# A change to a kernel

A Trainium2 kernel in Tile for eight cores. Each change is traced through the code before it is run; then its result is given, and at the end why.

## The inputs

From the reference program:

~~~python
kernel_name = 'mk_flamingo_gated_d2_seqx_r4_d7c4d1'
~~~

The reference program's inputs, by name, type and shape, before any split over the cores:

~~~text
x: bfloat16 [4, 1024, 256]
ctx_768: bfloat16 [4, 77, 192]
g_xattn: bfloat16 [2]
g_ffn: bfloat16 [2]
L0_xattn_Wq: bfloat16 [256, 256]
L0_xattn_bq: bfloat16 [256]
L0_xattn_Wk: bfloat16 [192, 256]
L0_xattn_bk: bfloat16 [256]
L0_xattn_Wv: bfloat16 [192, 256]
L0_xattn_bv: bfloat16 [256]
L0_ffn_gate_w: bfloat16 [8, 256]
L0_ffn_w1: bfloat16 [8, 512, 256]
L0_ffn_w2: bfloat16 [8, 256, 512]
L0_ffn_w3: bfloat16 [8, 512, 256]
L1_xattn_Wq: bfloat16 [256, 1024]
L1_xattn_Wk: bfloat16 [192, 1024]
L1_xattn_Wv: bfloat16 [192, 1024]
L1_xattn_Wo: bfloat16 [1024, 256]
L1_xattn_bo: bfloat16 [256]
L1_ffn_gate_w: bfloat16 [8, 256]
L1_ffn_w_gate: bfloat16 [8, 1024, 256]
L1_ffn_w_up: bfloat16 [8, 1024, 256]
L1_ffn_w_down: bfloat16 [8, 256, 1024]
~~~

## The kernel

This version passes the check below. Parts that the changes do not touch are left out, as marked.

~~~python
import contextlib
from concourse import bass, mybir
from concourse.kernels.custom_comms.operand import DstId, remote_transfer
from concourse.libnrt import PhysicalAddress, get_dma_mask_from_physical, logical_to_physical_core_id
BF = mybir.dt.bfloat16
F32 = mybir.dt.float32
ALU = mybir.AluOpType
ACTF = mybir.ActivationFunctionType
AX = mybir.AxisListType
GROUP = [list(range(8))]
P = 128
NT = 4
D = 256
LK = 77
HEADS = 16
LEVELS = 5
T = 32
JT = 10
ND = 7
NB = 8 + ND
JL = HEADS * LK - 9 * 128
EPS = 1e-5
def input_shard_spec():
    b = ("core_a", "core_b")
    return {
        "x": (b, "hbm", None),
        "ctx_768": (b, None, None),
        "L1_ffn_w_gate": ("hbm", None, None),
        "L1_ffn_w_up": ("hbm", None, None),
        "L1_ffn_w_down": ("hbm", None, None),
    }
def _route(arm, rank):
    lg = arm.logical
    src = logical_to_physical_core_id(lg, arm.node_id_4, trn_type="TRN2")
    dst = logical_to_physical_core_id(lg - lg % 8 + rank, arm.node_id_4, trn_type="TRN2")
    pa = PhysicalAddress.from_phys(dst)
    mask = get_dma_mask_from_physical(src, dst)
    return DstId(rid=pa.rid, pnc=pa.pnc), [e for e in range(16) if mask >> e & 1]
def _mask(engines):
    return sum(1 << e for e in engines)
def kernel(tc, ins, outs):
    nc = tc.nc
    V, A, G, PE = nc.vector, nc.scalar, nc.gpsimd, nc.tensor
    def full(k):
        t = ins[k]
        return t[tuple(slice(None) for _ in t.shape)]
# ... lines 47 to 54 left out
    ):
        def psA():
            return pa_pool.tile([P, 2, 512], F32, name="psa")
        def psB(dtype=F32):
            return pb_pool.tile([P, 512 if dtype == F32 else 1024], dtype, name="psb", tag="psb")
        bqk = cp.tile([1, 2, D], BF, name="bqk")
        ident = cp.tile([P, P], BF, name="ident")
        identf = cp.tile([P, P], F32, name="identf")
# ... lines 63 to 69 left out
        xb = ap.tile([P, NT, D], BF, name="xb")
        nc.sync.dma_start(out=xb[:], in_=full("x").flatten_outer_dims().rearrange("(n p) d -> p n d", p=P))
        ctx = ap.tile([LK, 192], BF, name="ctx")
        A.dma_start(out=ctx[:], in_=full("ctx_768").flatten_outer_dims())
        def load_c(k, n, eng):
            t = wp.tile([P, 2, n], BF, name=k, tag="wl" if n == 1024 else k, bufs=4 if n == 1024 else 1)
            eng.dma_start(out=t[:96, :, :], in_=ins[k][:, :].rearrange("(c p) h -> p c h", p=96))
            return t
        wk0 = load_c("L0_xattn_Wk", 256, A)
        wq0T = wp.tile([P, 2, D], BF, name="wq0T")
        nc.sync.dma_start_transpose(out=wq0T[:], in_=full("L0_xattn_Wq"))
        xT = ap.tile([P, 2, 512], BF, name="xT")
        nc.sync.dma_start_transpose(out=xT[:], in_=full("x").flatten_outer_dims())
        wv0 = load_c("L0_xattn_Wv", 256, A)
        bv = cp.tile([1, D], BF, name="bv")
        G.dma_start(out=bv[:], in_=full("L0_xattn_bv").unsqueeze(0))
        gin = cp.tile([P, 4], BF, name="gin")
        G.dma_start(out=gin[:, 0:2], in_=full("g_xattn").partition_broadcast(P))
        G.dma_start(out=gin[:, 2:4], in_=full("g_ffn").partition_broadcast(P))
        gws = cp.tile([8, 2, D], BF, name="gws")
        G.dma_start(out=gws[:, 0, :], in_=full("L0_ffn_gate_w"))
        G.dma_start(out=gws[:, 1, :], in_=full("L1_ffn_gate_w"))
        bo = cp.tile([1, D], BF, name="bo")
        G.dma_start(out=bo[:], in_=full("L1_xattn_bo").unsqueeze(0))
        def wbuf(shape, name):
            return bp.tile(shape, BF, name=name, tag="wbuf")
        wk1 = load_c("L1_xattn_Wk", 1024, nc.sync)
        wv1 = load_c("L1_xattn_Wv", 1024, nc.sync)
        wq1T = wp.tile([P, 8, D], BF, name="wq1T", tag="wl", bufs=4)
        nc.sync.dma_start_transpose(out=wq1T[:], in_=full("L1_xattn_Wq"))
        wo1 = wp.tile([P, 8, D], BF, name="wo1", tag="wl", bufs=4)
# ... lines 101 to 104 left out
        ys_d = nc.dram_tensor("ys_scratch", [NB * P, D], BF)
        ysv = ys_d[:, :].rearrange("(b p) d -> p b d", p=P)
# ... lines 107 to 109 left out
        ones = cp.tile([P, P], BF, name="ones")
        V.memset(ones[:], 1.0)
        tri = cp.tile([P, P], BF, name="tri")
        G.affine_select(out=tri[:], in_=ones[:], compare_op=ALU.is_gt, fill=0.0,
                        base=0, pattern=[[1, P]], channel_multiplier=-1)
        iota256 = cp.tile([P, D], F32, name="iota256")
        G.iota(iota256[:], pattern=[[1, D]], base=0, channel_multiplier=0, allow_small_or_imprecise_dtypes=True)
        iob = cp.tile([P, D], BF, name="iob")
        V.tensor_copy(out=iob[:], in_=iota256[:])
        jcol = cp.tile([P, 1], F32, name="jcol")
        pcol = cp.tile([P, 1], F32, name="pcol")
        G.iota(pcol[:], pattern=[[0, 1]], base=0, channel_multiplier=1, allow_small_or_imprecise_dtypes=True)
        sel4 = cp.tile([P, 4], F32, name="sel4")
# ... lines 123 to 125 left out
        blk = cp.tile([P, P], BF, name="blk")
        G.memset(blk[:], 0.0)
        jg = cp.tile([P, 1], F32, name="jg")
# ... lines 129 to 132 left out
        V.tensor_tensor(out=jcol[:], in0=pcol[:], in1=jg[:], op=ALU.subtract)
        onef = cp.tile([P, P], F32, name="onef")
        V.memset(onef[:], 1.0)
        tg = cp.tile([P, 4], F32, name="tg")
        A.activation(out=tg[:], in_=gin[:], func=ACTF.Exp, scale=2.0)
        V.tensor_scalar(out=tg[:], in0=tg[:], scalar1=1.0, scalar2=None, op0=ALU.add)
        V.reciprocal(out=tg[:], in_=tg[:])
        V.tensor_scalar(out=tg[:], in0=tg[:], scalar1=-2.0, scalar2=1.0, op0=ALU.mult, op1=ALU.add)
        pari = cp.tile([P, 2], F32, name="pari")
# ... lines 142 to 144 left out
        qm = cp.tile([P, 2, P], BF, name="qm")
        for k in range(2):
            V.tensor_scalar(out=qm[:, k, :], in0=ones[:], scalar1=pari[:, k:k + 1], scalar2=None, op0=ALU.mult)
        selT = cp.tile([P, HEADS * LK], BF, name="selT")
        hsel = cp.tile([P, JT, HEADS], BF, name="hsel")
# ... lines 150 to 155 left out
        triI = cp.tile([8, 8], BF, name="triI")
        tri8 = cp.tile([8, 8], BF, name="tri8")
        V.tensor_scalar(out=tri8[:], in0=tri[:8, :8], scalar1=128.0, scalar2=None, op0=ALU.mult)
        V.tensor_tensor(out=triI[:], in0=tri[:8, :8], in1=ident[:8, :8], op=ALU.add)
        thr3 = cp.tile([8, 3], F32, name="thr3")
        V.tensor_scalar(out=thr3[:], in0=iota256[:8, 1:4], scalar1=128.0, scalar2=None, op0=ALU.mult)
        dbase = cp.tile([P, 8 + ND], F32, name="dbase")
        V.tensor_scalar(out=dbase[:, 8:8 + ND], in0=iota256[:, 0:ND], scalar1=-128.0, scalar2=-1023.0, op0=ALU.mult, op1=ALU.add)
        V.tensor_scalar(out=dbase[:, 0:8], in0=iota256[:, 0:8], scalar1=-128.0, scalar2=896.0, op0=ALU.mult, op1=ALU.add)
        iob1 = cp.tile([P, P], BF, name="iob1")
        V.tensor_scalar(out=iob1[:], in0=iota256[:, 0:P], scalar1=1.0, scalar2=None, op0=ALU.add)
        ones1 = cp.tile([P, 1], F32, name="ones1")
        V.memset(ones1[:], 1.0)
        mhalf = cp.tile([P, 1], F32, name="mhalf")
        V.memset(mhalf[:], -0.5)
        epsc = cp.tile([P, 1], F32, name="epsc")
        V.memset(epsc[:], EPS)
        def ln_stats(src, tiles, after=None, out=None):
            n = len(tiles)
            st = kp.tile([P, n, 6], F32, name=f"bnst{n}")
            mv = kp.tile([P, n, 2], F32, name=f"bnmv{n}", bufs=4)
            rs = out if out is not None else kp.tile([P, n], F32, name=f"rstd{n}", bufs=4)[:]
            for k, i in enumerate(tiles):
                V.bn_stats(out=st[:, k, :], in_=src[:, i, :])
                V.bn_aggr(out=mv[:, k, :], in_=st[:, k, :])
            with tc.issue_after(after.ins) if after is not None else contextlib.nullcontext():
                A.activation(out=rs, in_=mv[:, :, 1], func=ACTF.Ln, bias=epsc[:])
            A.activation(out=rs, in_=rs, func=ACTF.Exp, scale=-0.5)
            return mv, rs
        def ln_apply(src, i, mv, rs, k, out):
            V.tensor_scalar(out=out, in0=src[:, i, :], scalar1=mv[:, k, 0:1], scalar2=rs[:, k:k + 1],
                            op0=ALU.subtract, op1=ALU.mult)
        dum = cp.tile([P, 1], F32, name="dum")
        A.preload_act_table_set("natural_log_exp_and_others")
        ctxT = ap.tile([P, 2, LK], BF, name="ctxT")
# ... lines 191 to 194 left out
        CK = ((0, 96), (1, 96))
        wmean = kp.tile([P, 2], F32, name="wmean")
        wc = ap.tile([P, 2, D], F32, name="wc")
        wcc = [ap.tile([P, 2, D], BF, name=f"wcc{k}") for k in range(2)]
        wj = kp.tile([P, D], BF, name="wj", bufs=1)
# ... lines 200 to 202 left out
        V.tensor_scalar(out=wmean[:], in0=wmean[:], scalar1=-1.0 / D, scalar2=None, op0=ALU.mult)
# ... lines 204 to 213 left out
        khl = ap.tile([P, 2, 2, LK], BF, name="khl")
        pkv = pk[:, 0:256].rearrange("p (t k) -> p t k", t=2)[:, :, 0:LK]
        V.tensor_copy(out=khl[:, 0], in_=pkv)
        V.tensor_tensor(out=khl[:, 1], in0=pkv, in1=khl[:, 0], op=ALU.subtract)
        pbq = psB()
        for ht in range(2):
            PE.matmul(pbq[:, ht * 128:(ht + 1) * 128], lhsT=bqk[0:1, 0, ht * 128:(ht + 1) * 128], rhs=ones[0:1, :],
                      start=True, stop=True)
        bqr = ap.tile([P, 2, P], BF, name="bqr")
        A.copy(out=bqr[:].rearrange("p t k -> p (t k)"), in_=pbq[:, 0:256])
        pb = psB()
        n = 0
# ... lines 226 to 229 left out
        bbc = ap.tile([P, LK], F32, name="bbc")
        V.tensor_copy(out=bbc[:], in_=pb[:, 0:LK])
        pA = psB()
        for dt in range(2):
            n = 0
            for ht in range(2):
                for w, hl in ((0, 0), (1, 0), (0, 1)):
                    pa_i = PE.matmul(pA[:, dt * 128:dt * 128 + LK], lhsT=wcc[w][:, ht, dt * 128:(dt + 1) * 128],
                              rhs=khl[:, hl, ht, :], start=n == 0, stop=n == 5)
                    n += 1
        Ac = ap.tile([P, 2, LK], F32, name="Ac")
        pAv = pA[:, 0:256].rearrange("p (t k) -> p t k", t=2)[:, :, 0:LK]
        A.copy(out=Ac[:], in_=pAv)
        Ahl = ap.tile([P, 2, 2, LK], BF, name="Ahl")
        V.tensor_copy(out=Ahl[:, 0], in_=pAv)
        ahl_i = V.tensor_tensor(out=Ahl[:, 1], in0=Ac[:], in1=Ahl[:, 0], op=ALU.subtract)
        pv = psB()
        for c, n in CK:
            with tc.issue_after(pa_i.ins):
                PE.matmul(pv[:LK, 0:D], lhsT=ctxT[:n, c, :], rhs=wv0[:n, c, :], start=c == 0, stop=False)
        PE.matmul(pv[:LK, 0:D], lhsT=ones[0:1, 0:LK], rhs=bv[0:1, :], start=False, stop=True)
        vf = ap.tile([LK, D], F32, name="vf")
        A.copy(out=vf[:], in_=pv[:LK, 0:D])
        mv0, rstd0 = ln_stats(xb, range(NT), ctx_i)
        pS = psB()
        lg = ap.tile([P, NT, LK], F32, name="lg")
        nmx = kp.tile([P, NT], F32, name="nmx")
        ex = ap.tile([P, NT, LK], F32, name="ex")
        sm = kp.tile([P, NT], F32, name="sm")
        rs = kp.tile([P, NT], F32, name="rs")
        eT = ap.tile([LK, 512], F32, name="eT")
        acc = ap.tile([P, NT, D], F32, name="acc")
        for i in range(NT):
            n = 0
            for dt in range(2):
                for hl in range(2):
                    PE.matmul(pS[:, i * 128:i * 128 + LK], lhsT=xT[:, dt, i * 128:(i + 1) * 128],
                              rhs=Ahl[:, hl, dt, :], start=n == 0, stop=n == 3)
                    n += 1
            V.scalar_tensor_tensor(out=lg[:, i, :], in0=pS[:, i * 128:i * 128 + LK], scalar=rstd0[:, i:i + 1],
                                   in1=bbc[:], op0=ALU.mult, op1=ALU.add)
            V.tensor_reduce(out=nmx[:, i:i + 1], in_=lg[:, i, :], axis=AX.X, op=ALU.max, negate=True)
            A.activation(out=ex[:, i, :], in_=lg[:, i, :], func=ACTF.Exp, bias=nmx[:, i:i + 1], accum_out=sm[:, i:i + 1])
        gwT = cp.tile([P, 2, 2, 8], F32, name="gwT")
        gwb = cp.tile([P, 2, 2, 8], BF, name="gwb")
        pt = psB(BF)
        for l in range(2):
            for dt in range(2):
                PE.transpose(out=pt[:, (l * 2 + dt) * 8:(l * 2 + dt + 1) * 8], in_=gws[:, l, dt * 128:(dt + 1) * 128],
                             identity=ident[:8, :8])
        V.tensor_copy(out=gwb[:].rearrange("p l t e -> p (l t e)"), in_=pt[:, 0:32])
        pm = psB()
# ... lines 282 to 284 left out
        for l in range(2):
            V.scalar_tensor_tensor(out=gwT[:, l], in0=pm[:, l * 8:(l + 1) * 8].unsqueeze(1).to_broadcast([P, 2, 8]),
                                   scalar=-1.0 / D, in1=gwb[:, l], op0=ALU.mult, op1=ALU.add)
        def gate_raw(pg, i, l, p=None):
            p = psB() if p is None else p
            for dt in range(2):
                PE.transpose(out=p[:, dt * 128:(dt + 1) * 128], in_=acc[:, i, dt * 128:(dt + 1) * 128], identity=identf[:])
            aT = kp.tile([P, 2, 128], F32, name="accT", bufs=3)
            A.copy(out=aT[:].rearrange("p t k -> p (t k)"), in_=p[:, 0:256])
            for dt in range(2):
                PE.matmul(pg[:, i * 8:(i + 1) * 8], lhsT=aT[:, dt, :], rhs=gwT[:, l, dt, :], start=dt == 0, stop=dt == 1)
        xnh = ap.tile([P, NT, D], BF, name="xnh", tag="xh", bufs=1)
        r0 = ap.tile([P, NT], F32, name="r0")
        pe_ = psB()
        for i in range(NT):
            ts = slice(i * 128, (i + 1) * 128)
            PE.transpose(out=pe_[:LK, ts], in_=ex[:, i, :], identity=identf[:])
            A.copy(out=eT[:, ts], in_=pe_[:LK, ts])
            V.reciprocal(out=rs[:, i:i + 1], in_=sm[:, i:i + 1])
            V.tensor_tensor(out=rs[:, i:i + 1], in0=rs[:, i:i + 1], in1=tg[:, 0:1], op=ALU.mult)
        for i in range(NT):
            if i % 2 == 0:
                po2 = psA()
                pg = psB() if i == 0 else pg
            po = po2[:, i % 2, 0:D]
            PE.matmul(po, lhsT=eT[:, i * 128:(i + 1) * 128], rhs=vf[:], start=True, stop=True)
            V.scalar_tensor_tensor(out=acc[:, i, :], in0=po, scalar=rs[:, i:i + 1], in1=xb[:, i, :],
                                   op0=ALU.mult, op1=ALU.add)
            gate_raw(pg, i, 0, po2[:, i % 2, 256:512])
            mv, _ = ln_stats(acc, (i,), out=r0[:, i:i + 1])
            xnh_i = V.tensor_scalar(out=xnh[:, i, :], in0=acc[:, i, :], scalar1=mv[:, 0, 0:1], scalar2=r0[:, i:i + 1],
                                    op0=ALU.subtract, op1=ALU.mult)
        wt = ap.tile([P, 2, NT], F32, name="wt")
        posu = ap.tile([P, NT, 2], mybir.dt.uint32, name="posu")
        val = ap.tile([P, NT, NB + 1], F32, name="val")
        eid = ap.tile([1, ND], mybir.dt.int32, name="eid")
        A.activation(out=dum[:], in_=r0[:, 3:4], func=ACTF.Silu)
        def route():
            gl = ap.tile([P, NT, 8], F32, name="gl")
            V.tensor_tensor(out=gl[:], in0=pg[:, 0:32].rearrange("p (n e) -> p n e", e=8),
                            in1=r0[:].unsqueeze(2).to_broadcast([P, NT, 8]), op=ALU.mult)
            m8 = ap.tile([P, NT, 8], F32, name="m8")
            i8 = ap.tile([P, NT, 8], mybir.dt.uint32, name="i8")
# ... lines 328 to 330 left out
            i8f = ap.tile([P, NT, 2], F32, name="i8f")
            V.tensor_copy(out=i8f[:], in_=i8[:, :, 0:2])
            oh = ap.tile([P, NT, 2, 8], BF, name="oh")
            V.tensor_tensor(out=oh[:], in0=iob[:, 0:8].unsqueeze(1).unsqueeze(1).to_broadcast([P, NT, 2, 8]),
                            in1=i8f[:].unsqueeze(3).to_broadcast([P, NT, 2, 8]), op=ALU.is_equal)
            m = ap.tile([P, NT, 8], BF, name="m")
            V.tensor_tensor(out=m[:], in0=oh[:, :, 0, :], in1=oh[:, :, 1, :], op=ALU.add)
            mf = m[:].rearrange("p n e -> p (n e)")
            pp = psB()
            PE.matmul(pp[:, 0:32], lhsT=tri[:], rhs=mf, start=True, stop=False)
            for s in range(1, NT):
                PE.matmul(pp[:, s * 8:32], lhsT=ones[:], rhs=mf[:, 0:32 - s * 8], start=False, stop=s == NT - 1)
            ppv = pp[:, 0:32].rearrange("p (n e) -> p n e", e=8)
            V.scalar_tensor_tensor(out=val[:, :, 0:8], in0=ppv, scalar=1.0, in1=m[:], op0=ALU.add, op1=ALU.mult)
            yield
            pc = psB()
            for i in range(NT):
                PE.matmul(pc[:8, 0:1], lhsT=m[:, i, :], rhs=ones[:, 0:1], start=i == 0, stop=i == NT - 1)
            nj = kp.tile([8, 3], F32, name="nj", bufs=1)
            nbf = kp.tile([8, 1], F32, name="nbf", bufs=1)
            V.tensor_scalar(out=nj[:], in0=thr3[:], scalar1=pc[:8, 0:1], scalar2=None, op0=ALU.is_lt, op1=ALU.add,
                            accum_out=nbf[:])
            nbb = ap.tile([8, P], BF, name="nbb")
            V.tensor_scalar(out=nbb[:], in0=ones[:8, :], scalar1=nbf[:], scalar2=None, op0=ALU.mult)
            PE.matmul(pc[:, 32:40], lhsT=nbb[:], rhs=tri8[:], start=True, stop=True)
            dl = kp.tile([P, 8], F32, name="dl", bufs=1)
            V.tensor_tensor(out=dl[:], in0=pc[:, 32:40], in1=dbase[:, 0:8], op=ALU.add)
            sh = kp.tile([P, NT, 8], F32, name="sh", bufs=1)
# ... lines 359 to 361 left out
            ps4 = kp.tile([P, NT, 2, 8], F32, name="ps4", bufs=1)
            V.tensor_tensor(out=ps4[:], in0=sh[:].unsqueeze(2).to_broadcast([P, NT, 2, 8]), in1=oh[:], op=ALU.mult)
            psr = kp.tile([P, NT, 2], F32, name="psr", bufs=1)
            V.tensor_reduce(out=psr[:], in_=ps4[:], axis=AX.X, op=ALU.add)
            posf = kp.tile([P, NT, 2], F32, name="posf", bufs=1)
            V.scalar_tensor_tensor(out=posf[:], in0=i8f[:], scalar=128.0, in1=psr[:], op0=ALU.mult, op1=ALU.add)
            V.tensor_copy(out=posu[:], in_=posf[:])
            u = kp.tile([P, 2 * NT, ND], F32, name="u", bufs=1)
            w = kp.tile([P, 2 * NT, ND], F32, name="w", bufs=1)
# ... lines 371 to 377 left out
            cmp = kp.tile([8, ND], BF, name="cmp", bufs=1)
# ... lines 379 to 381 left out
            d12 = kp.tile([P, NT], F32, name="d12")
# ... lines 383 to 388 left out
        kT1 = ap.tile([P, 8, LK], BF, name="kT1")
        vT1 = ap.tile([P, 8, LK], BF, name="vT1")
        A1 = ap.tile([P, 2, HEADS, LK], BF, name="A1")
        vo_d = nc.dram_tensor("vo_scratch", [HEADS, LK, D], BF)
        vo77p = [kp.tile([LK, 8, D], BF, name=f"vo77{q}", tag="aT", bufs=2) for q in range(2)]
        vo77 = [vo77p[q // 2][:, 4 * (q % 2):4 * (q % 2) + 4, :] for q in range(4)]
        vo = ap.tile([P, JT, D], BF, name="vo")
        G.memset(vo[64:128, 9, :], 0.0)
        vflat = vo_d[:, :, :].rearrange("h k d -> (h k) d")
        def pre_kv(wsrc, dst):
            p = psA()
            for it in range(8):
                for c, n in CK:
                    PE.matmul(p[:, it // 4, (it % 4) * 128:(it % 4) * 128 + LK], lhsT=wsrc[:n, c, it * 128:(it + 1) * 128],
                              rhs=ctxT[:n, c, :], start=c == 0, stop=c == 1)
            A.copy(out=dst[:], in_=p[:].rearrange("p b (t k) -> p (b t) k", t=4)[:, :, 0:LK])
        def pre_a1(dt, q):
            for par in range(2):
                p = psB()
                for t in range(2):
                    hh = q * 4 + t * 2 + par
                    lo = par * 64
                    PE.matmul(p[:, t * 128:t * 128 + LK], lhsT=wq1T[lo:lo + 64, hh // 2, dt * 128:(dt + 1) * 128],
                              rhs=kT1[lo:lo + 64, hh // 2, :], start=True, stop=True)
                A.mul(out=A1[:, dt, :, :].rearrange("p (q t r) k -> p q r t k", q=4, t=2)[:, q, par],
                      in_=p[:, 0:256].rearrange("p (t k) -> p t k", t=2)[:, :, 0:LK], mul=0.125)
        def pre_vo(q, wide=False):
            p = psA() if wide else None
            for par in range(2):
                b = p[:, par, :] if wide else psB()[:]
                for t in range(2):
                    hh = q * 4 + t * 2 + par
                    lo = par * 64
                    PE.matmul(b[:LK, t * D:(t + 1) * D], lhsT=vT1[lo:lo + 64, hh // 2, :], rhs=wo1[lo:lo + 64, hh // 2, :],
                              start=True, stop=True)
                if not wide:
                    A.copy(out=vo77[q].rearrange("k (t r) d -> k r t d", t=2)[:, par],
                           in_=b[:LK, :].rearrange("p (t d) -> p t d", t=2))
            if wide:
                A.copy(out=vo77[q].rearrange("k (t r) d -> k r t d", t=2), in_=p[:LK].rearrange("p r (t d) -> p r t d", t=2))
            nc.sync.dma_start(out=vo_d[q * 4:(q + 1) * 4, :, :].rearrange("h k d -> k h d"), in_=vo77[q])
            if q == 3:
                nc.sync.dma_start(out=vo[:, 0:9, :], in_=vflat[0:1152, :].rearrange("(t p) d -> p t d", p=P))
                nc.sync.dma_start(out=vo[:JL, 9, :], in_=vflat[1152:1232, :])
                nc.sync.dma_start(out=vo[JL:JL + 1, 9, :], in_=bo[:])
        pieces = [lambda t=t, q=q: pre_a1(t, q) for t in range(2) for q in range(4)]
        xn2 = ap.tile([P, NT, D], BF, name="xn2", tag="xh", bufs=1)
        xn2T = ap.tile([P, 2, 512], BF, name="xn2T", tag="x2T", bufs=1)
        def ln2(i, after=None):
            st = kp.tile([P, 6], F32, name="st2")
            mv = kp.tile([P, 2], F32, name="mv2", bufs=4)
            rstd = kp.tile([P, 1], F32, name="rstd2", bufs=4)
            V.bn_stats(out=st[:], in_=acc[:, i, :])
            V.bn_aggr(out=mv[:], in_=st[:])
            with tc.issue_after(after.ins):
                A.activation(out=rstd[:], in_=mv[:, 1:2], func=ACTF.Ln, bias=epsc[:])
            A.activation(out=rstd[:], in_=rstd[:], func=ACTF.Exp, scale=-0.5)
            V.tensor_scalar(out=xn2[:, i, :], in0=acc[:, i, :], scalar1=mv[:, 0:1], scalar2=rstd[:],
                            op0=ALU.subtract, op1=ALU.mult)
        pre_kv(wk1, kT1)
        pre_kv(wv1, vT1)
        steps = route()
        next(steps)
        y_d = nc.dram_tensor("y_scratch", [8 * P, D], BF)
        ydv = y_d[:, :].rearrange("(t p) d -> p t d", p=P)
        zt = cp.tile([P, D], BF, name="zt")
        G.memset(zt[:], 0.0)
        nc.sync.dma_start(out=ydv, in_=zt[:].unsqueeze(1).to_broadcast([P, 8, D]))
        ysb = kp.tile([P, 8, D], BF, name="ysb", tag="t4", bufs=4)
        hb = kp.tile([P, 4, 4, P], BF, name="hb", tag="t4", bufs=4)
        ohb = kp.tile([P, 2, 2, NT, P], BF, name="ohb", tag="t4", bufs=4)
        xsT = ap.tile([P, 2, 2, 2, P], BF, name="xsT", tag="xnT", bufs=1)
        def pick(q):
            n = min(2, NB - 2 * q)
            for i in range(NT):
                for k in range(n):
                    V.tensor_scalar(out=ohb[:, q % 2, k, i, :], in0=iob1[:], scalar1=val[:, i, 2 * q + k:2 * q + k + 1],
                                    scalar2=None, op0=ALU.is_equal)
            p = psB()
            for dt in range(2):
                for i in range(NT):
                    PE.matmul(p[:, dt * D:dt * D + n * 128].rearrange("p (k r) -> p k r", k=n),
                              lhsT=xnh[:, i, dt * 128:(dt + 1) * 128], rhs=ohb[:, q % 2, 0:n, i, :],
                              start=i == 0, stop=i == NT - 1)
            A.copy(out=xsT[:, q % 2, :, 0:n, :].rearrange("p t k r -> p t (k r)"),
                   in_=p[:].rearrange("p (t c) -> p t c", t=2)[:, :, 0:n * 128])
        def pick1(k):
            for i in range(NT):
                V.tensor_scalar(out=ohb[:, 0, k, i, :], in0=iob1[:], scalar1=val[:, i, k:k + 1], scalar2=None, op0=ALU.is_equal)
            p = psB()
            for dt in range(2):
                for i in range(NT):
                    PE.matmul(p[:, dt * 128:(dt + 1) * 128], lhsT=xnh[:, i, dt * 128:(dt + 1) * 128],
                              rhs=ohb[:, 0, k, i, :], start=i == 0, stop=i == NT - 1)
            A.copy(out=xsT[:, 0, :, k, :], in_=p[:, 0:D].rearrange("p (t r) -> p t r", t=2))
        eids = {}
        def ups(b):
            if b >= 8:
                eids[b] = nc.values_load(eid[0:1, b - 8:b - 7], engines=[mybir.EngineType.PE], min_val=0, max_val=7,
                                         skip_runtime_bounds_check_because="a count of 8 comparisons, clamped to 7")
            e = eids.get(b, b)
            pp = psA()
            for k, w in enumerate((w1a, w3a)):
                for f in range(4):
                    c = e * 512 + f * 128
                    for dt in range(2):
                        PE.matmul(pp[:, k, f * 128:(f + 1) * 128],
                                  lhsT=w[:, dt, c:c + 128] if b < 8 else w[:, dt, bass.ds(c, 128)],
                                  rhs=xsT[:, (b // 2) % 2, dt, b % 2, :], start=dt == 0, stop=dt == 1)
            s = kp.tile([P, 512], BF, name="s0")
            silu = A.activation(out=s[:], in_=pp[:, 0, :], func=ACTF.Silu)
            V.tensor_tensor(out=hb[:, b % 4].rearrange("p f k -> p (f k)"), in0=pp[:, 1, :], in1=s[:], op=ALU.mult)
            return silu
        def down(b):
            e = eids.get(b, b)
            po = psB()
            for f in range(4):
                PE.matmul(po[:, 0:D], lhsT=hb[:, b % 4, f, :],
                          rhs=w2a[:, f, e * D:(e + 1) * D] if b < 8 else w2a[:, f, bass.ds(e * D, D)],
                          start=f == 0, stop=f == 3)
            A.copy(out=ysb[:, b % 8, :], in_=po[:, 0:D])
            A.dma_start(out=ysv[:, b], in_=ysb[:, b % 8, :])
        for q in range(4):
            pre_vo(q, True)
        pick1(0)
        pick1(1)
        next(steps)
        for b in range(NB):
            if b % 2 == 0 and b + 2 < NB:
                pick(b // 2 + 1)
            silu = ups(b)
            if b:
                down(b - 1)
            if pieces and b > 1:
                pieces.pop(0)()
        nmT = ap.tile([P, 512], BF, name="nmT")
        rts = [ap.tile([P, 256], BF, name=f"rt{k}") for k in range(2)]
        for t in [nmT] + rts:
            G.memset(t[:], 0.0)
        eTs = [kp.tile([P, JT, 256], BF, name="eT1", tag="aT", bufs=2) for _ in range(2)]
        for t in eTs:
            G.memset(t[64:128, 9, :], 1.0)
        with tc.issue_after(silu.ins):
            pre_l = A.preload_act_table_set("natural_log_exp_and_others")
        down(NB - 1)
        yg = kp.tile([P, NT, 2, D], BF, name="yg", tag="t4", bufs=4)
        for i in range(NT):
            for k in range(2):
                gat_i = G.indirect_dma_start(out=yg[:, i, k], out_offset=None, in_=ys_d[:, :],
                                     in_offset=bass.IndirectOffsetOnAxis(ap=posu[:, i, k:k + 1], axis=0))
        wga = wbuf([P, 4, 2, 1024], "wga")
        wua = wbuf([P, 4, 2, 1024], "wua")
        wda = wbuf([P, 4, 8, D], "wda")
        wgT, wuT, wdT = ([t[:, e] for e in range(4)] for t in (wga, wua, wda))
        for e in range(4):
            tr_i = nc.sync.dma_start_transpose(out=wgT[e], in_=ins["L1_ffn_w_gate"][e])
            if e == 0:
                tc.add_manual_dep(tr_i.ins, gat_i.ins.name,
                                  mybir.DependencyInfo(mybir.DependencyClass.Sync, mybir.DependencyReason.DATA),
                                  reason="the gathers of the expert outputs go first")
            nc.sync.dma_start_transpose(out=wuT[e], in_=ins["L1_ffn_w_up"][e])
            nc.sync.dma_start_transpose(out=wdT[e], in_=ins["L1_ffn_w_down"][e])
        tc.no_sync_barrier()
        for i in range(NT):
            for k in range(2):
                V.scalar_tensor_tensor(out=acc[:, i, :], in0=yg[:, i, k, :], scalar=wt[:, k, i:i + 1], in1=acc[:, i, :],
                                       op0=ALU.mult, op1=ALU.add)
            ln2(i, pre_l)
            if i % 2 == 0:
                p = psB(BF)
            for dt in range(2):
                c = (i % 2) * 256 + dt * 128
                PE.transpose(out=p[:, c:c + 128], in_=xn2[:, i, dt * 128:(dt + 1) * 128], identity=ident[:])
            A.copy(out=xn2T[:, :, i * 128:(i + 1) * 128],
                   in_=p[:, (i % 2) * 256:(i % 2 + 1) * 256].rearrange("p (t k) -> p t k", t=2))
        A1f = A1[:].rearrange("p t h k -> p t (h k)")
        def tw(j):
            return 128 if j < 9 else JL
        def row_max(h):
            p = psB(BF)
            for k in range(2):
                i = 2 * h + k
                nm = kp.tile([P, HEADS], BF, name="nm", bufs=4)
                for g in range(2):
                    pp = psA()
                    for u in range(2):
                        for dt in range(2):
                            c = (2 * g + u) * 4 * LK
                            PE.matmul(pp[:, u, 0:4 * LK], lhsT=xn2T[:, dt, i * 128:(i + 1) * 128],
                                      rhs=A1f[:, dt, c:c + 4 * LK], start=dt == 0, stop=dt == 1)
                    V.tensor_reduce(out=nm[:, 8 * g:8 * g + 8].rearrange("p (u h) -> p u h", u=2),
                                    in_=pp[:, :, 0:4 * LK].rearrange("p u (h k) -> p u h k", h=4),
                                    axis=AX.X, op=ALU.max, negate=True)
                PE.transpose(out=p[:HEADS, k * 128:(k + 1) * 128], in_=nm[:], identity=ident[:])
            V.tensor_copy(out=nmT[:HEADS, h * 256:(h + 1) * 256], in_=p[:HEADS, 0:256])
        def exps(h):
            hs = slice(h * 256, (h + 1) * 256)
            for jj in range(5):
                p = psB()
                for q in range(2):
# ... lines 589 to 592 left out
                    for dt in range(2):
                        PE.matmul(o, lhsT=A1f[:, dt, js], rhs=xn2T[:, dt, hs], start=dt == 0, stop=False)
                    PE.matmul(o, lhsT=selT[:, js], rhs=nmT[:, hs], start=False, stop=True)
                if jj < 4:
                    A.activation(out=eTs[h][:, 2 * jj:2 * jj + 2, :].rearrange("p j t -> p (j t)"), in_=p[:], func=ACTF.Exp)
# ... lines 598 to 601 left out
        def sums(h):
            e_ = eTs[h]
            p = psB()
            for j in range(JT):
                w = tw(j)
                PE.matmul(p[:HEADS, 0:256], lhsT=hsel[:w, j, :], rhs=e_[:w, j, :], start=j == 0, stop=j == JT - 1)
            ls = kp.tile([HEADS, 256], F32, name="ls", bufs=1)
            A.activation(out=ls[:], in_=p[:HEADS, 0:256], func=ACTF.Ln)
            A.activation(out=rts[h][:HEADS, :], in_=ls[:], func=ACTF.Exp, scale=-1.0)
# ... lines 611 to 627 left out
        def values(h):
            e_ = eTs[h]
            for k in range(2):
                i = 2 * h + k
                po = psB()
                o = po[:, 0:D]
                for j in range(JT):
                    PE.matmul(o, lhsT=e_[:, j, k * 128:(k + 1) * 128], rhs=vo[:, j, :], start=j == 0, stop=j == JT - 1)
                V.scalar_tensor_tensor(out=acc[:, i, :], in0=o, scalar=tg[:, 1:2], in1=acc[:, i, :],
                                       op0=ALU.mult, op1=ALU.add)
# ... lines 638 to 647 left out
        xg_d = nc.dram_tensor("xg_scratch", [8 * P, D], BF)
        xgv = xg_d[:, :].rearrange("(t p) d -> p t d", p=P)
        rx = ap.tile([P, 8, 4, 3], BF, name="rx")
        V.tensor_copy(out=rx[:, :, :, 1], in_=pcol[:].unsqueeze(1).to_broadcast([P, 8, 4]))
        for t in range(8):
            V.memset(rx[:, t, :, 2], float(t))
        xn3b = ap.tile([P, NT, D], BF, name="xn3b", tag="xh", bufs=1)
        r3 = ap.tile([P, NT], F32, name="r3")
        pg = psB()
# ... lines 657 to 662 left out
        mx = kp.tile([P, NT], F32, name="mx1")
        V.tensor_reduce(out=mx[:], in_=pgv, axis=AX.X, op=ALU.max)
        ge = ap.tile([P, NT, 8], F32, name="ge")
        V.tensor_tensor(out=ge[:], in0=pgv, in1=mx[:].unsqueeze(2).to_broadcast([P, NT, 8]), op=ALU.subtract)
        V.tensor_tensor(out=ge[:], in0=ge[:], in1=r3[:].unsqueeze(2).to_broadcast([P, NT, 8]), op=ALU.mult)
        A.activation(out=ge[:], in_=ge[:], func=ACTF.Exp)
        sm = kp.tile([P, NT], F32, name="sm1")
        V.tensor_reduce(out=sm[:], in_=ge[:], axis=AX.X, op=ALU.add)
        V.reciprocal(out=sm[:], in_=sm[:])
        aff = ap.tile([P, 2, NT, 4], F32, name="aff")
        V.tensor_tensor(out=aff[:], in0=ge[:].rearrange("p n (g e) -> p g n e", g=2),
                        in1=sm[:].unsqueeze(1).unsqueeze(3).to_broadcast([P, 2, NT, 4]), op=ALU.mult)
        every = [wp.tile([P, 8, 2, D], BF, name=f"every{j}") for j in range(2)]
        for t in every:
            G.memset(t[:].rearrange("p r n d -> p (r n d)").bitcast(F32), 0.0)
        xgp = ap.tile([P, NT, D], BF, name="xgp")
        agp = ap.tile([P, NT, 4], F32, name="agp")
        ysum = ap.tile([P, NT, D], BF, name="ysum")
# ... lines 681 to 689 left out
        a = ap.tile([P, 8, 4], F32, name="a")
        own = kp.tile([P, NT, 4], F32, name="own")
        V.tensor_scalar(out=own[:], in0=aff[:, 0], scalar1=pari[:, 1:2], scalar2=None, op0=ALU.mult)
        V.scalar_tensor_tensor(out=a[:, 0:4, :], in0=aff[:, 1], scalar=pari[:, 0:1], in1=own[:], op0=ALU.mult, op1=ALU.add)
        cc.wait_inc(cc.sems[0], 16, acquire=[agp[:]])
        V.tensor_copy(out=a[:, 4:8, :], in_=agp[:])
        ar = ap.tile([P, 8, P], F32, name="ar", tag="f4", bufs=3)
        prow = psA()
        arep = ap.tile([P, 8, 4, T], F32, name="arep", tag="f4", bufs=3)
# ... lines 699 to 706 left out
        A.activation(out=dum[:], in_=ar[:, 0, 0:1], func=ACTF.Silu)
        arf = ar[:].rearrange("p t k -> p (t k)")
        step = 1.0 / T
        thr = kp.tile([P, 1], F32, name="thr")
        V.tensor_scalar(out=thr[:], in0=jcol[:], scalar1=step, scalar2=None, op0=ALU.mult)
        lo1 = kp.tile([P, 1], F32, name="lo1")
        V.memset(lo1[:], 0.0)
        junk = kp.tile([P, 1024], BF, name="junk", tag="t4", bufs=4)
        for lv in range(LEVELS):
            cnt = kp.tile([P, 1], F32, name="cnt")
            V.tensor_scalar(out=junk[:], in0=arf, scalar1=thr[:], scalar2=None, op0=ALU.is_ge, op1=ALU.add, accum_out=cnt[:])
            gk = kp.tile([P, 1], BF, name="gk")
# ... lines 719 to 721 left out
            base = kp.tile([P, 1], F32, name="base")
            V.tensor_scalar(out=base[:], in0=lo1[:], scalar1=-step, scalar2=None, op0=ALU.add)
            lo2 = kp.tile([P, 1], F32, name="lo2")
            if lv < LEVELS - 1:
                nb = kp.tile([P, 1], F32, name="nb")
                V.scalar_tensor_tensor(out=nb[:], in0=jcol[:], scalar=step / T, in1=base[:], op0=ALU.mult, op1=ALU.add)
                thr = kp.tile([P, 1], F32, name="thr")
# ... lines 729 to 733 left out
        lsel = kp.tile([P, 2, 4], F32, name="lsel")
        V.tensor_scalar(out=lsel[:, 0, :], in0=sel4[:], scalar1=lo1[:], scalar2=None, op0=ALU.mult)
        V.scalar_tensor_tensor(out=lsel[:, 1, :], in0=sel4[:], scalar=step, in1=lsel[:, 0, :], op0=ALU.mult, op1=ALU.add)
        plo = psB()
        PE.matmul(plo[:, 0:8], lhsT=onef[:], rhs=lsel[:].rearrange("p k e -> p (k e)"), start=True, stop=True)
        lohi = kp.tile([P, 2, 4], F32, name="lohi")
        V.tensor_copy(out=lohi[:].rearrange("p k e -> p (k e)"), in_=plo[:, 0:8])
        lo, hi = lohi[:, 0, :], lohi[:, 1, :]
        m2 = ap.tile([P, 8, 2, 4], BF, name="m2")
        V.tensor_tensor(out=m2[:, :, 0, :], in0=a[:], in1=hi.unsqueeze(1).to_broadcast([P, 8, 4]), op=ALU.is_ge)
        ge_lo = kp.tile([P, 8, 4], BF, name="ge_lo")
        V.tensor_tensor(out=ge_lo[:], in0=a[:], in1=lo.unsqueeze(1).to_broadcast([P, 8, 4]), op=ALU.is_ge)
        V.tensor_tensor(out=m2[:, :, 1, :], in0=ge_lo[:], in1=m2[:, :, 0, :], op=ALU.subtract)
# ... lines 747 to 760 left out
        cgt = kp.tile([P, 4], F32, name="cgt")
        V.tensor_copy(out=cgt[:], in_=pn[:, 0:4])
        ppv = pp_[:, 0:64].rearrange("p (t k e) -> p t k e", t=8, k=2)
        pe1 = kp.tile([P, 8, 4], F32, name="pe1")
        V.tensor_tensor(out=pe1[:], in0=ppv[:, :, 1, :], in1=cgt[:].unsqueeze(1).to_broadcast([P, 8, 4]), op=ALU.add)
        V.tensor_tensor(out=pe1[:], in0=pe1[:], in1=m2[:, :, 1, :], op=ALU.mult)
        pg1 = kp.tile([P, 8, 4], F32, name="pg1")
        V.tensor_tensor(out=pg1[:], in0=ppv[:, :, 0, :], in1=m2[:, :, 0, :], op=ALU.mult)
        V.tensor_tensor(out=pe1[:], in0=pe1[:], in1=pg1[:], op=ALU.add)
        un = kp.tile([P, 8, 4], F32, name="un")
        V.tensor_scalar(out=un[:], in0=ge_lo[:], scalar1=-4096.0, scalar2=4096.0, op0=ALU.mult, op1=ALU.add)
        pos = ap.tile([P, 8, 4], F32, name="pos")
        V.tensor_tensor(out=pos[:], in0=pe1[:], in1=un[:], op=ALU.add)
        V.tensor_copy(out=rx[:, :, :, 0], in_=a[:])
# ... lines 775 to 777 left out
        PT = ap.tile([P, 2, 8, P], BF, name="PT")
        xe = ap.tile([P, 2, D], BF, name="xe")
        U32 = mybir.dt.uint32
        Pms, gsls, idxs, xis = {}, {}, {}, {}
        def onehot(e):
            Pm = kp.tile([P, 8, D], BF, name="Pm", tag="t4", bufs=4)
            for t in range(8):
                V.tensor_scalar(out=Pm[:, t, :], in0=iob[:], scalar1=pos[:, t, e:e + 1], scalar2=None, op0=ALU.is_equal)
            Pms[e] = Pm
            xis[e] = kp.tile([P, 2, D], BF, name="xi", bufs=4)
        def slots(e):
            pgs = psB()
            for rh in range(2):
                for t in range(8):
                    PE.matmul(pgs[:, rh * 4:rh * 4 + 3], lhsT=Pms[e][:, t, rh * 128:(rh + 1) * 128], rhs=rx[:, t, e, :],
                              start=t == 0, stop=t == 7)
            gsl = kp.tile([P, 2, 4], F32, name="gsl", bufs=4)
            V.tensor_copy(out=gsl[:, :, 0:3], in_=pgs[:, 0:8].rearrange("p (r c) -> p r c", r=2)[:, :, 0:3])
            idx = kp.tile([P, 2, 8], U32, name="idx", bufs=4)
            V.scalar_tensor_tensor(out=idx[:, :, 0:1], in0=gsl[:, :, 2:3], scalar=128.0, in1=gsl[:, :, 1:2],
                                   op0=ALU.mult, op1=ALU.add)
            gsls[e], idxs[e] = gsl, idx
        def gather(e):
            p = psB(BF)
            for rh in range(2):
                xr = kp.tile([P, D], BF, name="xr", bufs=4)
                G.indirect_dma_start(out=xr[:], out_offset=None, in_=xg_d[:, :],
                                     in_offset=bass.IndirectOffsetOnAxis(ap=idxs[e][:, rh, 0:1], axis=0))
                for dt in range(2):
                    PE.transpose(out=p[:, dt * D + rh * 128:dt * D + (rh + 1) * 128], in_=xr[:, dt * 128:(dt + 1) * 128],
                                 identity=ident[:])
            A.copy(out=xis[e][:].rearrange("p t r -> p (t r)"), in_=p[:, 0:512])
        def expert_up(e):
            xi = xis[e]
            h = wp.tile([P, 8, D], BF, name="h1", tag="wl", bufs=4)
            for ip in range(4):
# ... lines 814 to 820 left out
                s_ = kp.tile([P, 512], BF, name="s1t")
# ... lines 822 to 825 left out
        def expert_down(e, h):
            pd = psB()
            for rh in range(2):
# ... lines 829 to 833 left out
                else:
                    ye = kp.tile([P, D], BF, name="ye", bufs=3)
# ... lines 836 to 863 left out
        yd = ap.tile([P, 8, D], BF, name="yd", tag="f4", bufs=3)
        for g in (1, 0):
            nc.sync.dma_start(out=yd[:, 4 * g:4 * g + 4], in_=ydv[:, 4 * g:4 * g + 4])
        def scatter(t0):
            py = psB()
            for k in range(2):
                o = py[:, k * D:(k + 1) * D]
                PE.matmul(o, lhsT=ident[:], rhs=yd[:, t0 + k, :], start=True, stop=False)
                for rh in range(2):
                    PE.matmul(o, lhsT=PT[:, rh, t0 + k, :], rhs=xe[:, rh, :], start=False, stop=rh == 1)
            return py
        of = outs[0][:, :, :].flatten_outer_dims().rearrange("(r n p) d -> p r n d", p=P, n=NT)
        yt = ap.tile([P, NT, D], BF, name="yt", tag="xnT", bufs=1)
        fin = ap.tile([P, NT, D], BF, name="fin", tag="x2T", bufs=1)
# ... lines 878 to 908 left out
~~~

## The check

Each version is built for the chip and then run in the instruction-level simulator with its race detector on. The run must end, and the outputs must be finite and agree with the reference within bounds. A version can fail by a data race, a semaphore race, a deadlock, NaN or inf, wrong values, a read of memory that it has not written, or a refusal by the build. The simulator fills memory that was never written with NaN and refuses most reads of bytes that still belong to an earlier tile. Tile gives a tile its slot at its first write; tiles of one tag take their slots in the order in which the code first writes them, while other ready work may be reordered; a deadlock over slots is found when the kernel is built.

## Change 1, to the kernel above

~~~diff
--- before.py
+++ after.py
@@ -252,6 +252,7 @@
         A.copy(out=vf[:], in_=pv[:LK, 0:D])
         mv0, rstd0 = ln_stats(xb, range(NT), ctx_i)
         pS = psB()
+        score_is = []
         lg = ap.tile([P, NT, LK], F32, name="lg")
         nmx = kp.tile([P, NT], F32, name="nmx")
         ex = ap.tile([P, NT, LK], F32, name="ex")
@@ -263,9 +264,10 @@
             n = 0
             for dt in range(2):
                 for hl in range(2):
-                    PE.matmul(pS[:, i * 128:i * 128 + LK], lhsT=xT[:, dt, i * 128:(i + 1) * 128],
+                    sc_i = PE.matmul(pS[:, i * 128:i * 128 + LK], lhsT=xT[:, dt, i * 128:(i + 1) * 128],
                               rhs=Ahl[:, hl, dt, :], start=n == 0, stop=n == 3)
                     n += 1
+            score_is.append(sc_i)
             V.scalar_tensor_tensor(out=lg[:, i, :], in0=pS[:, i * 128:i * 128 + LK], scalar=rstd0[:, i:i + 1],
                                    in1=bbc[:], op0=ALU.mult, op1=ALU.add)
             V.tensor_reduce(out=nmx[:, i:i + 1], in_=lg[:, i, :], axis=AX.X, op=ALU.max, negate=True)
@@ -292,7 +294,8 @@
             aT = kp.tile([P, 2, 128], F32, name="accT", bufs=3)
             A.copy(out=aT[:].rearrange("p t k -> p (t k)"), in_=p[:, 0:256])
             for dt in range(2):
-                PE.matmul(pg[:, i * 8:(i + 1) * 8], lhsT=aT[:, dt, :], rhs=gwT[:, l, dt, :], start=dt == 0, stop=dt == 1)
+                g_i = PE.matmul(pg[:, i * 8:(i + 1) * 8], lhsT=aT[:, dt, :], rhs=gwT[:, l, dt, :], start=dt == 0, stop=dt == 1)
+            return g_i
         xnh = ap.tile([P, NT, D], BF, name="xnh", tag="xh", bufs=1)
         r0 = ap.tile([P, NT], F32, name="r0")
         pe_ = psB()
@@ -303,14 +306,14 @@
             V.reciprocal(out=rs[:, i:i + 1], in_=sm[:, i:i + 1])
             V.tensor_tensor(out=rs[:, i:i + 1], in0=rs[:, i:i + 1], in1=tg[:, 0:1], op=ALU.mult)
         for i in range(NT):
-            if i % 2 == 0:
-                po2 = psA()
-                pg = psB() if i == 0 else pg
-            po = po2[:, i % 2, 0:D]
+            if i == 0:
+                po2, gt, pg = psA(), psA(), psB()
+            pc0 = (i // 2) * D
+            po = po2[:, i % 2, pc0:pc0 + D]
             PE.matmul(po, lhsT=eT[:, i * 128:(i + 1) * 128], rhs=vf[:], start=True, stop=True)
             V.scalar_tensor_tensor(out=acc[:, i, :], in0=po, scalar=rs[:, i:i + 1], in1=xb[:, i, :],
                                    op0=ALU.mult, op1=ALU.add)
-            gate_raw(pg, i, 0, po2[:, i % 2, 256:512])
+            gate_i = gate_raw(pg, i, 0, gt[:, i % 2, pc0:pc0 + D])
             mv, _ = ln_stats(acc, (i,), out=r0[:, i:i + 1])
             xnh_i = V.tensor_scalar(out=xnh[:, i, :], in0=acc[:, i, :], scalar1=mv[:, 0, 0:1], scalar2=r0[:, i:i + 1],
                                     op0=ALU.subtract, op1=ALU.mult)
@@ -443,10 +446,16 @@
             with tc.issue_after(after.ins):
                 A.activation(out=rstd[:], in_=mv[:, 1:2], func=ACTF.Ln, bias=epsc[:])
             A.activation(out=rstd[:], in_=rstd[:], func=ACTF.Exp, scale=-0.5)
-            V.tensor_scalar(out=xn2[:, i, :], in0=acc[:, i, :], scalar1=mv[:, 0:1], scalar2=rstd[:],
+            return V.tensor_scalar(out=xn2[:, i, :], in0=acc[:, i, :], scalar1=mv[:, 0:1], scalar2=rstd[:],
                             op0=ALU.subtract, op1=ALU.mult)
-        pre_kv(wk1, kT1)
-        pre_kv(wv1, vT1)
+        warm = xT[:, 0, :]
+        for n, t in ((7, pa_i), (6, score_is[1]), (6, score_is[3])):
+            with tc.issue_after(t.ins):
+                for _ in range(n):
+                    PE.matmul(gt[:, 1, :], lhsT=ident[:], rhs=warm, start=True, stop=True)
+        with tc.issue_after(gate_i.ins):
+            pre_kv(wk1, kT1)
+            pre_kv(wv1, vT1)
         steps = route()
         next(steps)
         y_d = nc.dram_tensor("y_scratch", [8 * P, D], BF)
@@ -458,11 +467,12 @@
         hb = kp.tile([P, 4, 4, P], BF, name="hb", tag="t4", bufs=4)
         ohb = kp.tile([P, 2, 2, NT, P], BF, name="ohb", tag="t4", bufs=4)
         xsT = ap.tile([P, 2, 2, 2, P], BF, name="xsT", tag="xnT", bufs=1)
+        order = [0, 1, 2, 8, 3, 9, 4, 10, 5, 11, 6, 12, 7, 13, 14]
         def pick(q):
             n = min(2, NB - 2 * q)
             for i in range(NT):
                 for k in range(n):
-                    V.tensor_scalar(out=ohb[:, q % 2, k, i, :], in0=iob1[:], scalar1=val[:, i, 2 * q + k:2 * q + k + 1],
+                    V.tensor_scalar(out=ohb[:, q % 2, k, i, :], in0=iob1[:], scalar1=val[:, i, order[2 * q + k]:order[2 * q + k] + 1],
                                     scalar2=None, op0=ALU.is_equal)
             p = psB()
             for dt in range(2):
@@ -482,7 +492,8 @@
                               rhs=ohb[:, 0, k, i, :], start=i == 0, stop=i == NT - 1)
             A.copy(out=xsT[:, 0, :, k, :], in_=p[:, 0:D].rearrange("p (t r) -> p t r", t=2))
         eids = {}
-        def ups(b):
+        def ups(n):
+            b = order[n]
             if b >= 8:
                 eids[b] = nc.values_load(eid[0:1, b - 8:b - 7], engines=[mybir.EngineType.PE], min_val=0, max_val=7,
                                          skip_runtime_bounds_check_because="a count of 8 comparisons, clamped to 7")
@@ -494,20 +505,21 @@
                     for dt in range(2):
                         PE.matmul(pp[:, k, f * 128:(f + 1) * 128],
                                   lhsT=w[:, dt, c:c + 128] if b < 8 else w[:, dt, bass.ds(c, 128)],
-                                  rhs=xsT[:, (b // 2) % 2, dt, b % 2, :], start=dt == 0, stop=dt == 1)
+                                  rhs=xsT[:, (n // 2) % 2, dt, n % 2, :], start=dt == 0, stop=dt == 1)
             s = kp.tile([P, 512], BF, name="s0")
             silu = A.activation(out=s[:], in_=pp[:, 0, :], func=ACTF.Silu)
-            V.tensor_tensor(out=hb[:, b % 4].rearrange("p f k -> p (f k)"), in0=pp[:, 1, :], in1=s[:], op=ALU.mult)
+            V.tensor_tensor(out=hb[:, n % 4].rearrange("p f k -> p (f k)"), in0=pp[:, 1, :], in1=s[:], op=ALU.mult)
             return silu
-        def down(b):
+        def down(n):
+            b = order[n]
             e = eids.get(b, b)
             po = psB()
             for f in range(4):
-                PE.matmul(po[:, 0:D], lhsT=hb[:, b % 4, f, :],
+                PE.matmul(po[:, 0:D], lhsT=hb[:, n % 4, f, :],
                           rhs=w2a[:, f, e * D:(e + 1) * D] if b < 8 else w2a[:, f, bass.ds(e * D, D)],
                           start=f == 0, stop=f == 3)
-            A.copy(out=ysb[:, b % 8, :], in_=po[:, 0:D])
-            A.dma_start(out=ysv[:, b], in_=ysb[:, b % 8, :])
+            A.copy(out=ysb[:, n % 8, :], in_=po[:, 0:D])
+            A.dma_start(out=ysv[:, b], in_=ysb[:, n % 8, :])
         for q in range(4):
             pre_vo(q, True)
         pick1(0)
@@ -519,8 +531,6 @@
             silu = ups(b)
             if b:
                 down(b - 1)
-            if pieces and b > 1:
-                pieces.pop(0)()
         nmT = ap.tile([P, 512], BF, name="nmT")
         rts = [ap.tile([P, 256], BF, name=f"rt{k}") for k in range(2)]
         for t in [nmT] + rts:
@@ -531,6 +541,8 @@
         with tc.issue_after(silu.ins):
             pre_l = A.preload_act_table_set("natural_log_exp_and_others")
         down(NB - 1)
+        for f in pieces:
+            f()
         yg = kp.tile([P, NT, 2, D], BF, name="yg", tag="t4", bufs=4)
         for i in range(NT):
             for k in range(2):
@@ -541,19 +553,23 @@
         wda = wbuf([P, 4, 8, D], "wda")
         wgT, wuT, wdT = ([t[:, e] for e in range(4)] for t in (wga, wua, wda))
         for e in range(4):
-            tr_i = nc.sync.dma_start_transpose(out=wgT[e], in_=ins["L1_ffn_w_gate"][e])
-            if e == 0:
-                tc.add_manual_dep(tr_i.ins, gat_i.ins.name,
+            for t, k in ((wgT, "L1_ffn_w_gate"), (wuT, "L1_ffn_w_up"), (wdT, "L1_ffn_w_down")):
+                w_i = nc.sync.dma_start_transpose(out=t[e], in_=ins[k][e])
+                tc.add_manual_dep(w_i.ins, gat_i.ins.name,
                                   mybir.DependencyInfo(mybir.DependencyClass.Sync, mybir.DependencyReason.DATA),
                                   reason="the gathers of the expert outputs go first")
-            nc.sync.dma_start_transpose(out=wuT[e], in_=ins["L1_ffn_w_up"][e])
-            nc.sync.dma_start_transpose(out=wdT[e], in_=ins["L1_ffn_w_down"][e])
         tc.no_sync_barrier()
+        last = None
+        fl = psB()
         for i in range(NT):
             for k in range(2):
-                V.scalar_tensor_tensor(out=acc[:, i, :], in0=yg[:, i, k, :], scalar=wt[:, k, i:i + 1], in1=acc[:, i, :],
-                                       op0=ALU.mult, op1=ALU.add)
-            ln2(i, pre_l)
+                with tc.issue_after(last.ins) if last is not None and k == 0 else contextlib.nullcontext():
+                    last = V.scalar_tensor_tensor(out=acc[:, i, :], in0=yg[:, i, k, :], scalar=wt[:, k, i:i + 1],
+                                                  in1=acc[:, i, :], op0=ALU.mult, op1=ALU.add)
+                for _ in range(4):
+                    PE.matmul(fl[:, 0:D], lhsT=ident[:], rhs=yg[:, i, k, :], start=True, stop=True)
+            xn_i = ln2(i, pre_l)
+            last = xn_i if i == 1 else last
             if i % 2 == 0:
                 p = psB(BF)
             for dt in range(2):
~~~

### Trace

1. Hunks in diff order.
   - `score_is` collects the last score matmul of each i.
   - `gate_raw` returns its last matmul.
   - The attention loop takes `po2`, `gt` (psA, two banks each) and `pg` (psB) once, with column offset `pc0`.
   - `ln2` returns its V instruction.
   - 19 warm matmuls write `gt[:, 1, :]`, and `pre_kv` is issued after `gate_i`.
   - `order` permutes the 15 expert blocks in `pick`, `ups` and `down`.
   - `pieces` moves behind `down(NB - 1)`.
   - All 12 weight transposes gain a dependency on `gat_i`.
   - The combine loop gains `fl` (psB), 32 filler matmuls and issue edges.

2. Attention tiles.
   - Slices: i=0 gives bank 0 columns 0:256. i=1 gives bank 1 columns 0:256. i=2 gives `pc0 = 256`, bank 0 columns 256:512. i=3 gives bank 1 columns 256:512. The same holds for `gt`, with transposes at `dt * 128` inside the slice. All are in bounds, and no output crosses a bank.
   - Does the `start=True` of i=2 harm i=0 in the same bank? The Trainium skill's PSUM page states that the flag clears the written-bits over the bank, not the data. Each `po` is one complete matmul, so nothing later accumulates onto i=0.
   - Can V read i=0 of bank 0 while PE writes i=2? Tile orders two engines in one bank of one tile, so that pair is serialized.

3. Slots for `po2` and `gt`.
   - Both are live at once, so psA needs two slots. The pool lines are among 47 to 54, left out, and the count is unknown.
   - With two slots, `po2` takes one and `gt` the other. `pre_kv(wk1)` follows `gate_i` and needs `po2` released, whose last reader is the V multiply of i=3. `pre_kv(wv1)` needs `gt` released, after the last warm matmul.
   - Does a warm matmul wait on `pre_kv`? Its operands are `ident` and `xT`, and its edges go to `pa_i`, `score_is[1]` and `score_is[3]`, all earlier. There is no cycle.

4. Warm matmuls.
   - `PE.matmul(gt[:, 1, :], lhsT=ident[:], rhs=warm, ...)`: bf16 [128,128] by bf16 [128,512] gives 512 fp32 columns, exactly one bank.
   - `xT` was filled by the transposing DMA and has its own tag, so the bytes are written and still its own.
   - Could the edge to `pa_i` let a warm matmul overwrite gate data before `A.copy` reads it? `issue_after` only adds an edge. The warm writes are traced after the copies of i=1 and i=3 from bank 1, so Tile keeps the write-after-read. They run late, which costs only their purpose.
   - Later reads of `gt`: none. The 19 writes are on one engine, and the Trainium skill says matmuls complete in program order.

5. Names. The warm loop rebinds `n` and `t` in the kernel's scope. `pre_kv` binds its own `n`, `pick` has a local one, `ups` and `down` take it as a parameter, and the `pieces` lambdas bind `t=t`. In the transposes loop `t` is `wgT`, `wuT` or `wdT`, each a list of four APs, so `t[e]` is right.

6. `order` in `pick`.
   - The list has 15 entries and names 0 to 14 once each. `pick1(0)` and `pick1(1)` use columns 0 and 1, which match `order[0]` and `order[1]`.
   - Trip b=0: `pick(1)` reads columns 2 and 8 into `xsT[:, 1]`. Trip b=6: `pick(4)` reads `order[8] = 5` and `order[9] = 11` into half 0. Trip b=12: `pick(7)` has n=1 and reads `order[14] = 14` into half 1.
   - Is `val` column 8 written that early? `route` is partly left out. Columns 8 to 14 and `eid` belong to its part after the first yield. The second `next(steps)` stands before the loop, and no other `next` is printed between it and the first former use. The former loop therefore also relied on the values being traced before it.

7. `ups` and `down`.
   - n=3: b=8, `eids[8]` is loaded from `eid[0:1, 0:1]`, and `xsT[:, 1, dt, 1]` is read, exactly what `pick(1)` wrote for k=1. `hb[:, 3]` is written; `down(3)` runs in trip 4, reads `hb[:, 3]` and `eids[8]`, and stores to `ysv[:, 8]`.
   - n=14: b=14, `xsT[:, 1, dt, 0]`, `hb[:, 2]`, `ysb[:, 6]`, `ysv[:, 14]`.
   - The half reused by `pick(2)` in trip 2 was last read by `ups(1)`; Tile orders that write after read. `ysb[:, n % 8]` is reused after its DMA has read it, through a tracked dependency.
   - All 15 row blocks are stored under their true b, so `posu` still addresses the right rows.
   - Dynamic weight reads now come at n=3 instead of n=8, before the static reads of experts 3 to 7. Are those weights loaded? The load lines are partly left out, but they precede the loop. The register's 0..7 bounds cover all eight experts, so the dependency has to cover the full range.

8. `pieces`. The old loop popped all eight by b=9; now all eight are called at once. `A1` is first read in `row_max`, after them. Each uses psB and releases it by its `A.mul`; `kT1` and `wq1T` are filled. The multiplication after the table preload is not an exponential or logarithm, and the skill says such cheap functions stand in every set. `silu` returned by `ups(14)` is still the last one before `pre_l`.

9. Transposes. Each waits for `gat_i`, traced earlier. The gathers need `ys_d` stores and `posu`, neither of which waits on the new weights. There is no cycle. All 12 stay on the sync stream.

10. Combine loop.
    - `fl[:, 0:D]` is 256 columns of one bank. `yg[:, i, k, :]` is filled by its own gather, and the matmuls wait for it.
    - `fl` is held until i=3 while `p` takes one more psB slot per pair of i. The layer-two gate already holds `pg` while `gate_raw` takes another psB, so at least two slots exist. The second `p` waits only for the first pair's `A.copy`.
    - The edges: i=1 after the k=1 add of i=0; i=2 after `xn_i` of i=1; i=3 after the k=1 add of i=2. All point backwards on V. `acc` arithmetic is unchanged.

11. Weighing. No printed line leads to a fault. The riskiest new access is the warm write over `gt[:, 1, :]`, closed by its trace position after the `A.copy` reads in `gate_raw`. What remains open is the unseen psA slot count and the earlier dynamic weight reads. The forecast is a pass.

Verdict before the run: it passes the check (chance of passing: 83 in 100).

### Result

The version passed the check.

## Why change 1 passed

A near version read memory that it had not written, or went out of bounds:

~~~text
concourse.bass_interp.WorkerFailure: Worker process crashed during simulation: 1 (exit code 1), 2 (exit code 1), 3 (exit code 1), 4 (exit code 1), 5 (exit code 1), 6 (exit code 1), 7 (exit code 1), 8 (exit code 1)
Worker 1 raised RuntimeError: Attempt to read data for sbuf tensor L1_xattn_Wk_150 (id: 19) accessed memory that's partially uninitialized
(The other workers' errors are in this exception's `raised`, and on stderr.)
~~~

From that version to this one:

~~~diff
--- before.py
+++ after.py
@@ -449,5 +449,5 @@
             return V.tensor_scalar(out=xn2[:, i, :], in0=acc[:, i, :], scalar1=mv[:, 0:1], scalar2=rstd[:],
                             op0=ALU.subtract, op1=ALU.mult)
-        warm = wk1[:, 0, 0:512]
+        warm = xT[:, 0, :]
         for n, t in ((7, pa_i), (6, score_is[1]), (6, score_is[3])):
             with tc.issue_after(t.ins):
~~~

The weakest place is the moving operand of the added warm matmuls, `PE.matmul(gt[:, 1, :], lhsT=ident[:], rhs=warm, start=True, stop=True)`. `ident` spans 128 partitions, so `warm` must hold written bytes on all 128. The line that keeps this right is `warm = xT[:, 0, :]`. `xT` is `[P, 2, 512]`, and `nc.sync.dma_start_transpose(out=xT[:], ...)` writes the whole tile, so the slice is 128 partitions by 512 written columns.

The near version differs only in `warm = wk1[:, 0, 0:512]`. `wk1` comes from `load_c`, which allocates `[P, 2, n]` but loads `t[:96, :, :]`. Partitions 96 to 127 are never written in any printed line. The message names `L1_xattn_Wk_150` and calls the accessed memory "partially uninitialized", which fits 96 written partitions out of 128. The passing reads of `wk1` stay inside the load: `pre_kv` slices `wsrc[:n, c, ...]` with n = 96 from `CK`.

The deciding rule, that a read of never-written bytes such as this matmul's is refused, comes from the check and the message. The written extents come from the code.

The trace in hindsight. The forecast was right. Step 4 decided it: "`xT` was filled by the transposing DMA and has its own tag, so the bytes are written and still its own." It did not compare the written partitions with the 128 read, the point on which the near version fails.

Step 1 is false in saying that all 12 weight transposes gain a dependency on `gat_i`: the former code already gave one to the transpose into `wgT[0]`, so 11 gain it. Step 11 misplaced the risk in naming the warm write over `gt[:, 1, :]` as "The riskiest new access"; the near run shows the risk in the read of `warm`.

Steps 3, 6, 7 and 10 rested partly on left-out lines: the pool sizes, parts of `route`, the expert weight loads and the layer-two gate. The pass settles for the build and simulator that the slots suffice and that the earlier reads of `val`, `eid` and the weights find written data; for the chip it settles nothing.

To carry over. When an added matmul reads an existing tile merely as filler, compare the partitions its operand spans with those its load writes: `load_c` fills 96 of the 128 allocated, while the transposing load of `xT` fills the whole tile.
